# A change to a kernel

A Trainium2 kernel in raw Bass. Each change is traced through the code before it is run; then its result is given, and at the end why.

## The inputs

From the reference program:

~~~python
kernel_name = 'mk_metaformer_d2_conv_nchw256_r2_0f2673'
~~~

The reference program's inputs, by name, type and shape:

~~~text
x: float32 [2, 128, 48, 48]
L0_conv_qkv_w: float32 [384]
L0_conv_qkv_b: float32 [384]
L0_conv_out_w: float32 [128, 128]
L0_conv_pos_table: float32 [225, 8]
L0_ffn_router_w: float32 [8, 128]
L0_ffn_w1: float32 [8, 128, 128]
L0_ffn_b1: float32 [8, 128]
L0_ffn_w2: float32 [8, 128, 128]
L0_ffn_b2: float32 [8, 128]
L1_conv_W1: float32 [1, 1, 9, 1, 1]
L1_conv_W2: float32 [32, 1, 9, 9]
L1_conv_conv1_w: float32 [32, 128]
L1_conv_conv1_b: float32 [32]
L1_conv_conv2_w: float32 [128, 32]
L1_conv_conv2_b: float32 [128]
L1_conv_gn1_g: float32 [32]
L1_conv_gn1_b: float32 [32]
L1_conv_gnm_g: float32 [32]
L1_conv_gnm_b: float32 [32]
L1_conv_gn2_g: float32 [128]
L1_conv_gn2_b: float32 [128]
L1_ffn_gate_w: float32 [128, 16]
L1_ffn_gate_b: float32 [16]
L1_ffn_w1: float32 [16, 128, 256]
L1_ffn_w2: float32 [16, 128, 256]
L1_ffn_w3: float32 [16, 256, 128]
~~~

## The kernel

This version passes the check below. Parts that the changes do not touch are left out, as marked.

~~~python
import concourse.bass as bass
from concourse import mybir
from contextlib import ExitStack
def metaformer_program(nc, x_tok, params, consts, pos_bias, out_wT, conv1_wT, conv2_wT, w2_rows, w1_conv,
                       router_wT, gate_wT, gate_b, moe0_w1, moe0_w2, moe0_b1, moe0_b2, moe1_w12, moe1_w3, out):
    fp32 = mybir.dt.float32
    i32 = mybir.dt.int32
    ALU = mybir.AluOpType
    ACT = mybir.ActivationFunctionType
    AX = mybir.AxisListType.X
    ds = bass.ds
    P = 128
    NB = 2
    IMG = 48
    NT = IMG * IMG
    TT = NT // P
    HEADS, HD, WS, WK = 8, 16, 4, 8
    NW = IMG // WS
    HW_ = NW // 2
    STEPS = 2 * NW
    Q = WS * WS
    KEYS = WK * WK
    GRID = NW + 1
    GROW = GRID * Q
    TG = 3
    NG = TT // TG
    EX = (8, 16)
    RING = 4
    GW = 1
    BITS = 4
    J = -(-((2 * NT + (P - 1) * EX[1]) // P) // RING) * RING
    WORDS = J // RING
    EMAX = max(EX)
# ... lines 34 to 40 left out
    KX, KA = 9, 3
    names = {}
    ctx = ExitStack()
    with ctx:
        def sb(name, shape, dt=fp32):
            return ctx.enter_context(nc.sbuf_tensor(name, shape, dt))
        def S(name):
            if name not in names:
                names[name] = ctx.enter_context(nc.semaphore(name))
            return names[name]
# ... lines 51 to 54 left out
        comb_dram = [nc.dram_tensor(f"combine{b}", (NG * ROWS, P), fp32).ap() for b in range(NB)]
        XT = [sb(f"residual{b}", [P, TT, P]) for b in range(NB)]
        TN = [sb(f"normed{b}", [P, TT, P]) for b in range(NB)]
        QY = [sb(f"qy{b}", [P, NT]) for b in range(NB)]
        big = sb("padded_or_w12", [P, EX[1] * 512 + 4 * RING * P])
        KG = [big[:, b * GRID * GROW:(b + 1) * GRID * GROW].rearrange("p (y n) -> p y n", n=GROW) for b in range(NB)]
# ... lines 61 to 76 left out
        gath = sb("gathered_or_att", [P, 2 * TT * P])
        G = [gath[:, k * TT * P:(k + 1) * TT * P].rearrange("p (t c) -> p t c", c=P) for k in range(2)]
# ... lines 79 to 84 left out
        OS = [att2[:, (2 + h) * W:(3 + h) * W].rearrange("p (a h w q) -> p a h w q", a=2, h=2, q=Q) for h in range(2)]
        TOEP = sb("toeplitz", [P, KA * KX, P])
        CON = sb("consts", [P, 5 * P + HEADS // 2 + 2 + 32 + 7 * 32 + EMAX + J + TT + RING])
        IDN, TRI, ONE, G2, G8 = (CON[:, k * P:(k + 1) * P] for k in range(5))
        o = 5 * P
        HM, PAR, I32, DJ = CON[:, o:o + 4], CON[:, o + 4:o + 6], CON[:, o + 6:o + 38], CON[:, o + 38:o + 38 + 224]
        o += 38 + 224
        REV, JI, T128 = CON[:, o:o + EMAX], CON[:, o + EMAX:o + EMAX + J], CON[:, o + EMAX + J:o + EMAX + J + TT]
        o += EMAX + J + TT
        POW = CON[:, o:o + RING]
        PRM = sb("params", [P, 16])
        (QW, QB, KW, KB, VW, VB, C1B, N1G, N1B, NMG, NMB, C2B, N2G, N2B) = (PRM[:, k:k + 1] for k in range(14))
# ... lines 97 to 102 left out
        W2R = sb("conv_rows", [P, 12, KX])
        W1C = sb("conv_chan", [P, 9])
        BAND = sb("band", [P, 32])
        BND = sb("band_term", [P, 32])
# ... lines 107 to 111 left out
        STT = [sb(f"ln_stats{b}", [P, TT, 6]) for b in range(NB)]
        LNV = [sb(f"ln_values{k}", [P, 7, TT]) for k in range(2)]
        RT = sb("route", [P, 6, EMAX * TT])
        RS = sb("route_small", [P, 8, EMAX])
        RV = sb("route_rows", [P, 4, TT])
# ... lines 117 to 119 left out
        COMB = sb("combine", [P, NG, EX[0], TG])
        POS = [sb(f"slot{b}", [P, 2, TT], i32) for b in range(NB)]
        GATE = [sb(f"gate{b}", [P, 2, TT]) for b in range(NB)]
        o = 0
        def carve(n, width):
            nonlocal o
            views = [att2[:, o + k * width:o + (k + 1) * width] for k in range(n)]
            o += n * width
# ... lines 128 to 132 left out
        CMT = [a.rearrange("p (g n) -> p g n", n=P) for a in carve(NB, NG * P)]
# ... lines 134 to 136 left out
        XG, YG = ([big[:, o + (2 * k + h) * RING * P:o + (2 * k + h + 1) * RING * P].rearrange("p (r c) -> p r c", c=P)
                   for h in range(2)] for k in range(2))
        XS, YS = ([g[h][:, r, :] for h in range(2) for r in range(RING)] for g in (XG, YG))
# ... lines 140 to 142 left out
        def of_step(a, wy, hf):
            return a[:, :].rearrange("p (r w h q) -> p r w h q", w=HW_, h=2, q=Q)[:, wy, :, hf, :]
        def attend(step, n):
            def at(k):
                b, s = divmod(n - k, STEPS)
                return (n - k, b, s // 2) if 0 <= b < NB else None
            step(n % 2, at)
        block = ctx.enter_context(nc.Block())
        def groups(kind, *where):
            return [(kind, *where, g) for g in range(NG)]
        def every(start, step, pieces):
            return [(start + int(k * step), piece) for k, piece in enumerate(pieces)]
        def taps(b, first, last):
            return [("XT", b, m, min(m + 3, last)) for m in range(first, last, 3)]
        def normed(*ln):
            return [("LN", *ln), ("SQ", *ln), ("LV", *ln), *groups("LT", *ln)]
        def choice(l, b, first, last):
            return [("RC", l, b, k) for k in range(first, last)]
        def routing(l, b):
            return [*normed("LR", l, b), *groups("RT", l, b), ("LG", l, b), ("RC", l, b, 0), ("RE", l, b)]
        def beside(kind, first, last, pieces):
            marks = {}
            for n, piece in pieces:
                marks.setdefault(n, []).append(piece)
            assert all(first <= n < last for n in marks)
            for n in range(first, last):
# ... lines 169 to 186 stand in the diff
            (33, ("RX", 1)), *every(28, 4, groups("AN", "LR", 0, 1))])
        order += [("LN", "XL", 0)]
        order += beside("D", half + DLAG, DN + DLAG, [
            (52, ("SQ", "XL", 0)), (52, ("LV", "XL", 0)), *every(53, 1, groups("LT", "XL", 0)), *every(54, 1, groups("XG", 0)),
            *every(56, 2, groups("AN", "XL", 0)), (61, ("XC", 0)), (62, ("XCE", 0)), (62, ("GN", "XC", 0)), (65, ("GS", "XC", 0)), (67, ("GQ", "XC", 0)),
            (69, ("XCH", 0)), *every(71, 1, taps(0, 0, 54)), (89, ("GN", "XM", 0)), (91, ("GS", "XM", 0)), (93, ("GQ", "XM", 0)), (95, ("XMH", 0)),
            *every(96, 1, [("XU", 0, n) for n in range(4)])])
        order += [*normed("XL", 1), *[("XU", 0, n) for n in range(4, 8)], ("GN", "XU", 0), *groups("XG", 1), ("GS", "XU", 0), ("GQ", "XU", 0),
                  ("XC", 1), ("XCE", 1), ("GN", "XC", 1), ("GS", "XC", 1), ("GQ", "XC", 1), ("XCH", 1), *groups("XUH", 0),
                  *taps(1, 0, 9), *groups("XZ", 0), *groups("AN", "XL", 1), *taps(1, 9, 24), *routing(1, 0), *taps(1, 24, 54),
                  *choice(1, 0, 1, 6), ("GN", "XM", 1), ("GS", "XM", 1), ("RP", 0), ("GQ", "XM", 1), ("XMH", 1), ("RS", 0),
                  *[("XU", 1, n) for n in range(8)], ("GN", "XU", 1), ("GS", "XU", 1), ("GQ", "XU", 1), *groups("XUH", 1), *groups("XZ", 1),
                  *routing(1, 1), *choice(1, 1, 1, 6), ("RP", 1), ("RS", 1),
                  *[("M", b) for b in range(NB)], *[("F", b) for b in range(NB)]]
        group_no = {ph: k for k, ph in enumerate(ph for ph in order if ph[0] in ("LNA", "YA", "RT", "LG", "RX", "XG", "XZ"))}
        lns = [ph[1:] for ph in order if ph[0] == "LN"]
        gns = [ph[1:] for ph in order if ph[0] == "GN"]
        normed_by = {"LNA": ("LNA",), "XG": ("XL",), "RT": ("LR",)}
# ... lines 205 to 212 stand in the diff
            *ln, g = ph
            return ln[0] in ("LNA", "LR", "XL") and not (g % 2 == 0 and tuple(ln) in (("LNA", 0), ("LNA", 1), ("XL", 1), ("LR", 1, 0), ("LR", 1, 1)))
        lt_of = {k: [ph[1:] for ph in order if ph[0] == "LT" and on_act(*ph[1:]) == k] for k in (False, True)}
        def ln_set(ln):
            return LNV[lns.index(ln) % 2]
        def ln_wait(eng, *ph):
            k = on_act(*ph)
            eng.wait_ge(S("ln_done_act" if k else "ln_done_dve"), lt_of[k].index(ph) + 1)
        def ln_wait_all(eng, *ln):
            for k in (False, True):
                mine = [g for g in range(NG) if on_act(*ln, g) == k]
                if mine:
                    ln_wait(eng, *ln, mine[-1])
        def t_bank(n):
            return banks[t_banks[n]]
        def t_wait_full(eng, n):
            eng.wait_ge(S("t_full"), n + 1)
        def t_wait_read(eng, n):
            eng.wait_ge(S(f"t_read{t_banks[n]}"), t_turn[n] + 1)
        def t_wait_bank(eng, n):
            if t_turn[n]:
                eng.wait_ge(S(f"t_read{t_banks[n]}"), t_turn[n])
            if n >= behind_attention:
                eng.wait_ge(S("attn_y"), NB * NW)
        def t_wait_all_read(eng, *ph):
            last = [group_no[(*ph, g)] for g in range(NG)]
            for k in sorted({t_banks[n] for n in last}):
                t_wait_read(eng, max(n for n in last if t_banks[n] == k))
        def t_read(ins, n):
            ins.then_inc(S(f"t_read{t_banks[n]}"), 1)
        def normed_group(pe, *ph):
            kind, *where, b, g = ph
            ln_wait(pe, *normed_by[kind], *where, b, g)
            pe_group(pe, group_no[ph], [TN[b][:, g * TG + k, :] for k in range(TG)])
        def pe_group(pe, n, srcs):
            t_wait_bank(pe, n)
            for k, a in enumerate(srcs):
                ins = nc.tensor.transpose(t_bank(n)[:, k * P:(k + 1) * P], a, IDN)
# ... lines 251 to 255 left out
        def gn_cols(ph):
            name, b = ph
            return banks[{"XC": C1, "XM": TAP, "XU": UP}[name][b][0]][:, DG:DG + 2]
# ... lines 259 to 263 left out
        def gather_part(t):
            return t // TG if t < TT - 1 else NG
        def run(**phases):
            for name, *where in order:
                if name in phases:
                    phases[name](*where)
        def tile_groups(eng, b, step, lag, experts=True):
            E = EX[1]
# ... lines 272 to 289 left out
            n = J // RING
            turns = (n - 2) // 2
            group(0, 0, 0, first=True)
            group(1, 1, 1)
            with eng.Fori(1, turns + 1) as turn:
                for h in range(2):
                    group(turn * 2 + h, h, turn * 2 + h)
            for q in range(2 * turns + 2, n):
                group(q, q % 2, q)
            group(n, n % 2, None, last=True)
# ... lines 300 to 306 stand in the diff
                    sp.dma_start(BIAS[:, :], pos_bias).then_inc(S("consts_in"), 16)
                    sp.dma_start(OWT[:, :], out_wT).then_inc(S("consts_in"), 16)
            for dst, src in ((C1W, conv1_wT), (C2W, conv2_wT), (W1C, w1_conv), (RW[0], router_wT), (RW[1], gate_wT), (GB, gate_b)):
                sp.dma_start(dst[:, :], src).then_inc(S("small_in"), 16)
            sp.dma_start(W2R[:, :, :], w2_rows).then_inc(S("small_in"), 16)
            sp.dma_start(W1E[:, :, :], moe0_w1).then_inc(S("moe0_in"), 16)
            sp.dma_start(W2E[:, :, :], moe0_w2).then_inc(S("moe0_in"), 16)
            sp.dma_start(B1C[:, :], moe0_b1).then_inc(S("moe0_in"), 16)
            sp.dma_start(B2D[:, :], moe0_b2).then_inc(S("moe0_in"), 16)
            sp.dma_start(W3[:, :, :, :], moe1_w3).then_inc(S("moe1_in"), 16)
            def grid(b):
                return xv_dram[b].rearrange("(y x n) c -> y x n c", y=GRID, x=GRID)
            def windows_out(b):
                ln_wait_all(sp, "LNA", b)
                two = grid(b)[0:NW].rearrange("(g two) x n c -> two g x n c", two=2)
                tn = TN[b][:, :, :].rearrange("p (g k) c -> p k g c", k=TG)
                for k, half, x0, p0, p1 in ((0, 0, 0, 0, P), (1, 0, 8, 0, P // 2), (1, 1, 0, P // 2, P), (2, 1, 4, 0, P)):
                    dst = two[half][:, x0:x0 + (p1 - p0) // Q].rearrange("g x n c -> (x n) g c")
                    sp.dma_start(dst, tn[p0:p1, k]).then_inc(S(f"window_rows{b}"), 16)
            def window_right(b):
                v = grid(b)
                sp.wait_ge(S(f"window_rows{b}"), 64)
                right = v[0:NW].rearrange("y x (a e) c -> x y a e c", e=WS)
                for e in range(WS):
                    sp.dma_start(right[NW][:, :, e], right[NW - 1][:, :, WS - 1]).then_inc(S(f"window_right{b}"), 16)
            def window_bottom(b):
                sp.wait_ge(S(f"window_right{b}"), 16 * WS)
                rows = xv_dram[b].rearrange("(y x a f) c -> y x a (f c)", y=GRID, x=GRID, a=WS)
                sp.dma_start(rows[NW], rows[NW - 1][:, WS - 1:WS].broadcast_to([GRID, WS, WS * P])).then_inc(S(f"window_bottom{b}"), 16)
            def values(n):
                b, s = divmod(n, STEPS)
# ... lines 338 to 340 left out
                if s == STEPS - 2:
# ... lines 342 to 344 left out
                for yb in range(2):
                    src = grid(b)[row + yb][hf:hf + NW].rearrange("(n w x) q c -> w (x q) n c", w=2, x=2)
                    for wl in range(2):
                        p0 = KEYS * wl + 2 * Q * yb
                        sp.dma_start(VT[n % 4][p0:p0 + 2 * Q], src[wl]).then_inc(S(f"v_in{n % 4}"), 16)
# ... lines 350 to 353 left out
            def combine_rows(b):
                t_wait_read(sp, group_no[("RX", b)])
                sp.dma_start(comb_dram[b][0:P, :], CMS[:, 0:P]).then_inc(S(f"comb_stored{b}"), 16)
                sp.dma_start(comb_dram[b][P:NG * ROWS, :], CMS[0:NG * ROWS - P, P:2 * P]).then_inc(S(f"comb_stored{b}"), 16)
                sp.wait_ge(S(f"comb_stored{b}"), 32)
                sp.dma_start(CMT[b][0:ROWS, :, :], comb_dram[b].rearrange("(g r) p -> r g p", r=ROWS)).then_inc(S(f"comb_rows{b}"), 16)
            def gates(k):
                b, q = divmod(k, 2 * NG)
                if k >= 3:
                    sp.wait_ge(S("gated"), 4 * (k - 2))
                rows = comb_dram[b][q * 4 * TG:(q + 1) * 4 * TG, :].rearrange("r p -> (r p)")
                sp.dma_start(GB_[k % 3].rearrange("p e n -> p (e n)"), rows.unsqueeze(0).broadcast_to([P, 4 * DG])).then_inc(S(f"gates{k % 3}"), 16)
            def moe(b):
                n = J // RING
                ys = ys_dram[b].rearrange("(q r p) c -> q p r c", p=P, r=RING)
                def load(q, h, b=b):
# ... lines 370 to 372 left out
                    elif b:
# ... lines 374 to 378 left out
                def load_first(b):
                    sp.wait_ge(S(f"scattered{b}"), 16 * 2 * TT)
# ... lines 381 to 389 left out
                for q in range(2 * turns, n):
                    if q + 2 < n:
                        load(q + 2, q % 2)
                    elif q == n - 1 and b == 0:
# ... lines 394 to 397 left out
            for n in range(NB * STEPS):
# ... lines 399 to 408 left out
            sp.wait_ge(S("probs"), NB * STEPS)
            gates(0)
            sp.wait_ge(S("p_transposed"), NB * STEPS)
            gates(1)
            sp.wait_ge(S("weighed"), NB * STEPS)
            gates(2)
            sp.wait_ge(S("attn_y"), NB * NW)
            sp.wait_ge(S("scores"), NB * STEPS)
            for k in range(3, 4 * NG):
# ... lines 418 to 421 left out
                if k == 2 * NG - 1:
# ... lines 423 to 426 left out
            moe(0)
            moe(1)
            for b in range(NB):
                for g in range(NG):
                    sp.wait_ge(S("out_ready"), b * NG + g + 1)
                    sp.dma_start(out[b, :, g * TG:(g + 1) * TG, :], XT[b][:, g * TG:(g + 1) * TG, :]).then_inc(S("out_stored"), 16)
            sp.wait_ge(S("out_stored"), 16 * NB * NG)
        @block.gpsimd
        def _(pool):
# ... lines 436 to 459 stand in the diff
                out_ = QBD[n % 4].rearrange("p w (h q) -> p w h q", q=Q)
                nc.gpsimd.tensor_tensor(out_, of_step(QY[b], row, n % 2).unsqueeze(2).broadcast_to([P, HW_, HEADS // 2, Q]),
                                        HM.unsqueeze(1).unsqueeze(3).broadcast_to([P, HW_, HEADS // 2, Q]),
                                        ALU.mult).then_inc(S("qbd"), 1)
            def shift(n):
                hf = n % 2
                pool.wait_ge(S("maxed"), n + 1)
                sb_ = SB_[hf].rearrange("p (w k) -> p w k", k=KEYS)
                nc.gpsimd.tensor_tensor(sb_, sb_, MXS[:, hf, :].unsqueeze(2).broadcast_to([P, HW_, KEYS]), ALU.subtract).then_inc(S("shifted"), 1)
            def norm(n):
# ... lines 470 to 475 left out
                nc.gpsimd.tensor_tensor(pn, pe_, RRC[:, hf, :].unsqueeze(2).broadcast_to([P, HW_, KEYS]), ALU.mult).then_inc(S("probs"), 1)
            def att(hf, at):
# ... lines 478 to 486 left out
            def add_normed(*ph):
                *ln, g = ph
                b, tiles = ln[-1], slice(g * TG, (g + 1) * TG)
                ln_wait(pool, *ph)
                nc.gpsimd.tensor_tensor(XT[b][:, tiles, :], XT[b][:, tiles, :], TN[b][:, tiles, :], ALU.add).then_inc(S(f"normed_added{b}"), 1)
            def dense(n):
                if n < DN:
# ... lines 494 to 497 left out
                    nc.gpsimd.tensor_tensor(HB[n % DRING], HB[n % DRING], GB_[k % 3][:, n % 4, :], ALU.mult).then_inc(S("gated"), 1)
            def pad(b):
# ... lines 500 to 502 left out
            def scatter(b):
                pool.wait_ge(S(f"routed{b}"), 1)
                pool.wait_ge(S(f"sorted_zero{b}"), 16 * (J // RING))
                for t in range(TT):
                    for k in range(2):
                        nc.gpsimd.indirect_dma_start(xs_dram[b], bass.IndirectOffsetOnAxis(ap=POS[b][:, k, t:t + 1], axis=0),
                                                     TN[b][:, t, :], None).then_inc(S(f"scattered{b}"), 16)
            def gather(b):
                for h in range(2):
                    pool.wait_ge(S(f"ys_out{h}"), 16 * (b + 1) * through_buffer(h))
                if b == 0:
                    pool.wait_ge(S("gated"), DN)
                for t in range(TT):
                    if b and t % TG == 0:
                        pool.wait_ge(S("out_ready"), t // TG + 1)
                    for k in range(2):
# ... lines 519 to 525 stand in the diff
                hf = n % 2
                if n % STEPS == 0:
                    t_wait_all_read(pe, "LNA", b)
                pe.wait_ge(S("edge"), b + 1)
                pe.wait_ge(S("qbd"), n + 1)
                if n >= 2:
                    pe.wait_ge(S("biased"), n - 1)
                for w in range(HW_):
                    k0 = (2 * w + hf) * Q
                    for m in (slice(0, P // 2), slice(P // 2, P)):
                        ins = nc.tensor.matmul(banks[2 + hf][m, w * KEYS:(w + 1) * KEYS], QBD[n % 4][m, w, :],
                                               KG[b][m, row:row + 2, k0:k0 + 2 * Q], start=True, stop=True)
                ins.then_inc(S("scores"), 1)
            def transposes(n):
                hf = n % 2
# ... lines 541 to 558 left out
            def project(n, b, row):
                r = row + b * NW
# ... lines 561 to 563 left out
                for a in range(2):
                    ins = nc.tensor.matmul(banks[1][:, 0:NW * Q], OWP[:, a, :], OS[row % 2][:, a].rearrange("p h w q -> p (h w q)"),
                                           start=(a == 0), stop=(a == 1))
                ins.then_inc(S("projected"), 1)
            def att(hf, at):
# ... lines 569 to 578 left out
            def attended(b, g):
                pe.wait_ge(S("attn_y"), b * NW + 2 * g + 2)
                pe_group(pe, group_no[("YA", b, g)], [QY[b][:, (g * TG + k) * P:(g * TG + k + 1) * P] for k in range(TG)])
            def logits(l, b):
                E, n = EX[l], group_no[("LG", l, b)]
                if l == 0 and b == 0:
                    pe.wait_ge(S("small_in"), 16 * 7)
                t_wait_all_read(pe, "RT", l, b)
                t_wait_bank(pe, n)
                for t in range(TT):
                    ins = nc.tensor.matmul(t_bank(n)[:, t * E:(t + 1) * E], CM[b][:, t * P:(t + 1) * P], RW[l][:, :], start=True, stop=True)
                ins.then_inc(S("t_full"), 1)
            def comb_rows(b):
# ... lines 592 to 595 left out
                nc.tensor.transpose(t_bank(n)[:, 0:P], c[:, 0:P], IDN)
                nc.tensor.transpose(t_bank(n)[0:NG * ROWS - P, P:2 * P], c[:, P:NG * ROWS], IDN).then_inc(S("t_full"), 1)
            def dense(n):
                def hid(n):
                    b, m = divmod(n, NG * EX[0])
                    g, e = divmod(m, EX[0])
                    if n == 0:
                        pe.wait_ge(S("moe0_in"), 64)
                        pe.wait_ge(S("biased"), NB * STEPS)
                    if e == 0:
                        t_wait_read(pe, group_no[("RT", 0, b, g)])
# ... lines 607 to 610 left out
                def ym(n):
                    gg, e = divmod(n, EX[0])
                    b, g = divmod(gg, NG)
                    acc = banks[YBANK[gg % 2]]
                    pe.wait_ge(S("gated"), n + 1)
                    if e == 0:
                        if g == 0:
                            pe.wait_ge(S(f"comb_rows{b}"), 16)
                            pe.wait_ge(S("pt_out"), NB * STEPS)
# ... lines 620 to 622 left out
                    for t in range(TG):
                        ins = nc.tensor.matmul(acc[:, t * P:(t + 1) * P], HB[n % DRING][:, t * P:(t + 1) * P], W2E[:, e, :],
                                               start=False, stop=(e == EX[0] - 1 and t == TG - 1))
# ... lines 626 to 630 left out
            def route_b(b):
                E = EX[1]
                pe.wait_ge(S("chosen"), b + 1)
                nc.tensor.matmul(banks[6][:, 0:TT * E], TRI, RT[:, 5, 0:TT * E], start=True, stop=True)
                nc.tensor.matmul(banks[7][:, 0:TT * E], ONE, RT[:, 5, 0:TT * E], start=True, stop=True).then_inc(S("prefix"), 1)
            def moe(b):
                if b == 0:
                    pe.wait_ge(S("moe1_in"), 16 * (1 + EX[1] // 2))
                    for k in range(NB):
                        t_wait_all_read(pe, "RT", 1, k)
# ... lines 641 to 676 left out
            def group_stats(name, b):
                n, mat = gns.index((name, b)), G8 if name == "XU" else G2
# ... lines 679 to 682 left out
            def conv1(b):
                t_wait_all_read(pe, "XG", b)
                if b == 0:
                    pe.wait_ge(S("o_out"), NB * STEPS)
# ... lines 687 to 689 left out
                for hh in range(2):
                    for r in range(4):
                        ins = nc.tensor.matmul(banks[C1[b][hh]][32 * r:32 * r + 32, 0:HALF], C1W[:, :],
                                               xin[:, hh * NW * NW // 2:(hh + 1) * NW * NW // 2, r, :], start=True, stop=True)
                ins.then_inc(S("conv1"), 1)
            def taps(b, first, last):
                if first == 0:
                    pe.wait_ge(S("hp_ready"), b + 1)
                    if b == 0:
                        pe.wait_ge(S("toeplitz"), 4)
                    else:
                        pe.wait_ge(S("y_read"), NB * NG)
                for m in range(first, last):
                    hh, n = divmod(m, KA * KX)
                    a, kx = divmod(n, KX)
                    ins = nc.tensor.matmul(banks[TAP[b][hh]][:, 0:HALF], TOEP[:, n, :],
                                           HP[b][:, hh * NW // 2 + a:hh * NW // 2 + a + NW // 2, kx:kx + IMG],
                                           start=(n == 0), stop=(n == KA * KX - 1))
                if last == 2 * KA * KX:
# ... lines 709 to 720 left out
            def conv_sum(b, g):
                pe.wait_ge(S("z3_ready"), b * NG + g + 1)
                pe_group(pe, group_no[("XZ", b, g)], [QY[b][:, (g * TG + k) * P:(g * TG + k + 1) * P] for k in range(TG)])
            run(LNA=lambda *w: normed_group(pe, "LNA", *w), A=lambda n: attend(att, n), YA=attended, RT=lambda *w: normed_group(pe, "RT", *w), LG=logits, RX=comb_rows,
                D=dense, RP=route_b, M=moe, XG=lambda *w: normed_group(pe, "XG", *w), XC=conv1, XT=taps, GS=group_stats, XU=conv2, XZ=conv_sum)
        @block.scalar
        def _(act):
            def sqrt_of(*ph):
                act.wait_ge(S("ln_var"), lns.index(ph) + 1)
                lv = ln_set(ph)
                nc.scalar.activation(lv[:, 4, :], lv[:, 3, :], ACT.Sqrt).then_inc(S("ln_std"), 1)
            def normalize(*ph):
# ... lines 733 to 736 left out
                lv = ln_set(ln)
                act.wait_ge(S("ln_coef"), lns.index(ln) + 1)
                if ln == ("LR", 0, b):
                    act.wait_ge(S(f"window_rows{b}"), 64)
                for t in range(g * TG, (g + 1) * TG):
                    ins = nc.scalar.activation(TN[b][:, t, :], XT[b][:, t, :], ACT.Identity, bias=lv[:, 6, t:t + 1], scale=lv[:, 5, t:t + 1])
                ins.then_inc(S("ln_done_act"), 1)
            def evac(dst, *ph):
                n, g = group_no[ph], ph[-1]
                t_wait_full(act, n)
                t_read(nc.scalar.activation(dst[:, g * TG * P:(g + 1) * TG * P], t_bank(n)[:, 0:TG * P], ACT.Copy), n)
            def lna(b, g):
# ... lines 749 to 754 stand in the diff
                src = t_bank(n)[:, 0:TG * P]
                nc.scalar.activation(QY[b][:, g * TG * P:(g + 1) * TG * P], src, ACT.Identity, bias=QS[:, 1:2], scale=QS[:, 0:1]).then_inc(S("q_ready"), 1)
            def expo(n):
                hf = n % 2
                act.wait_ge(S("shifted"), n + 1)
                if n >= 2:
                    act.wait_ge(S("probs"), n - 1)
                nc.scalar.activation(PE_[hf], SB_[hf], ACT.Exp).then_inc(S("exps"), 1)
            def outs(n):
                hf = n % 2
                act.wait_ge(S("p_transposed"), n + 1)
                if n == 0:
# ... lines 767 to 773 left out
            def o_out(n, b, row):
                hf, r = n % 2, row + b * NW
# ... lines 776 to 778 left out
                nc.scalar.activation(OS[row % 2][:, :, hf].rearrange("p a w q -> p w a q"), banks[6 + hf][:, 0:192].rearrange("p (w a q) -> p w a q", a=2, q=Q),
                                     ACT.Identity, bias=VB, scale=VW).then_inc(S("o_out"), 1)
            def y_out(b, row):
                act.wait_ge(S("projected"), row + 1 + b * NW)
                nc.scalar.activation(QY[b][:, :].rearrange("p (r w h q) -> p r w h q", w=HW_, h=2, q=Q)[:, row].rearrange("p w h q -> p h w q"),
                                     banks[1][:, 0:NW * Q].rearrange("p (h w q) -> p h w q", h=2, q=Q), ACT.Copy).then_inc(S("attn_y"), 1)
            def att(hf, at):
# ... lines 786 to 793 left out
            def logit_exp(l, b):
# ... lines 795 to 798 left out
                nc.scalar.activation(RT[:, 1, 0:TT * EX[l]], RT[:, 0, 0:TT * EX[l]], ACT.Exp).then_inc(S("logit_exp"), 1)
            def dense(n):
# ... lines 801 to 806 left out
            def moe(b):
# ... lines 808 to 817 left out
                def tail(j, r, h):
                    act.wait_ge(S("y_full1"), j + 1 + b * J)
                    ys_free(act, b, j, r, h)
                    nc.scalar.activation(YS[h * RING + r], banks[6 + r % 2][:, 0:P], ACT.Copy).then_inc(S("y_ready"), 1)
# ... lines 822 to 830 left out
            def gn_sqrt(name, b):
                gv, n = GVB[b], gns.index((name, b))
                act.wait_ge(S("gn_var"), n + 1)
                nc.scalar.activation(gv[:, 6:7], gv[:, 5:6], ACT.Sqrt).then_inc(S("gn_std"), 1)
            def gn_coef(name, b):
                act.wait_ge(S("gn_coef"), gns.index((name, b)) + 1)
# ... lines 837 to 843 left out
            def conv_padded(b):
                norm = gn_coef("XC", b)
                act.wait_ge(S("pad_zero"), b + 1)
                for hh in range(2):
                    ins = nc.scalar.activation(HP[b][:, 1 + hh * NW // 2:1 + (hh + 1) * NW // 2, 4:4 + IMG],
# ... lines 849 to 855 left out
            def conv2(b, n):
                cm = CM[b][:, :].rearrange("p (n y x) -> p n y x", y=WS, x=WS)
                r, hh = divmod(n, 2)
                act.wait_ge(S("up"), b * 8 + n + 1)
                nc.scalar.activation(cm[:, hh * NW * NW // 2:(hh + 1) * NW * NW // 2, r, :],
                                     banks[UP[b][n % len(UP[b])]][:, 0:HALF].rearrange("p (n x) -> p n x", x=WS),
                                     ACT.Identity, bias=C2B).then_inc(S("up_out"), 1)
            def conv_out(b, g):
                norm = gn_coef("XU", b)
                cols = slice(g * DG, (g + 1) * DG)
                nc.scalar.activation(QY[b][:, cols], CM[b][:, cols], ACT.Relu, **norm).then_inc(S("z3_ready"), 1)
            def route_a(l, b, g):
# ... lines 868 to 874 stand in the diff
        def _(dve):
            chain = [0]
            def link(ins):
                chain[0] += 1
                ins.then_inc(S("dve_chain"), 1)
                dve.wait_ge(S("dve_chain"), chain[0])
            tt, ts = nc.vector.tensor_tensor, nc.vector.tensor_scalar
            def tile_stats(b, g):
                for t in range(g * TG, (g + 1) * TG):
                    ins = nc.vector.bn_stats(STT[b][:, t, :], XT[b][:, t, :])
                if g == NG - 1:
                    link(ins)
            def layer_norm(*ph):
                b, eps = ph[-1], 1e-5 if ph[0] == "LR" else 1e-6
                n, lv = lns.index(ph), ln_set(ph)
# ... lines 890 to 892 left out
                tt(lv[:, 0, :], me, mo, ALU.add)
                tt(lv[:, 1, :], me, mo, ALU.subtract)
                link(tt(lv[:, 2, :], ve, vo, ALU.add))
                ts(lv[:, 0, :], lv[:, 0, :], 0.5, None, ALU.mult)
                link(tt(lv[:, 1, :], lv[:, 1, :], lv[:, 1, :], ALU.mult))
                link(nc.vector.scalar_tensor_tensor(lv[:, 3, :], lv[:, 1, :], float(P // 4), lv[:, 2, :], ALU.mult, ALU.add))
                ts(lv[:, 3, :], lv[:, 3, :], 1.0 / P, eps, ALU.mult, ALU.add).then_inc(S("ln_var"), 1)
            def coefficients(*ph):
                lv = ln_set(ph)
                dve.wait_ge(S("ln_std"), lns.index(ph) + 1)
                link(nc.vector.reciprocal(lv[:, 5, :], lv[:, 4, :]))
                nc.vector.scalar_tensor_tensor(lv[:, 6, :], lv[:, 0, :], -1.0, lv[:, 5, :], ALU.mult, ALU.mult).then_inc(S("ln_coef"), 1)
            def normalize(*ph):
                *ln, g = ph
                b, lv = ln[-1], ln_set(tuple(ln))
                if on_act(*ph):
                    return
                for t in range(g * TG, (g + 1) * TG):
                    ins = ts(TN[b][:, t, :], XT[b][:, t, :], lv[:, 0, t:t + 1], lv[:, 5, t:t + 1], ALU.subtract, ALU.mult)
                ins.then_inc(S("ln_done_dve"), 1)
            def prepare():
                dve.wait_ge(S("consts_in"), 64)
                ts(QS[:, 0:1], QW, HD ** -0.5, None, ALU.mult)
                ts(QS[:, 1:2], QB, HD ** -0.5, None, ALU.mult).then_inc(S("q_scaled"), 1)
                for a in range(2):
# ... lines 918 to 931 stand in the diff
                right = KG[k].rearrange("p y (x a e) -> p x y a e", a=WS, e=WS)
                link(nc.vector.tensor_copy(right[:, NW, 0:NW], right[:, NW - 1, 0:NW, :, WS - 1:WS].broadcast_to([P, NW, WS, WS])))
                rows = KG[k].rearrange("p y (x a e) -> p y a x e", a=WS, e=WS)
                nc.vector.tensor_copy(rows[:, NW], rows[:, NW - 1, WS - 1:WS].broadcast_to([P, WS, GRID, WS])).then_inc(S("edge"), 1)
            def three(ap):
                return ap.rearrange("p (w k) -> p w k", k=KEYS)
            def top(n):
                hf = n % 2
                dve.wait_ge(S("scores"), n + 1)
                if n >= 2:
                    dve.wait_ge(S("exps"), n - 1)
                tt(three(SB_[hf]), three(banks[2 + hf][:, 0:W]), BIAS[:, :].unsqueeze(1).broadcast_to([P, HW_, KEYS]), ALU.add).then_inc(S("biased"), 1)
                dve.wait_ge(S("biased"), n + 1)
                nc.vector.tensor_reduce(MXS[:, hf, :], three(SB_[hf]), AX, ALU.max).then_inc(S("maxed"), 1)
            def sums(n):
                hf = n % 2
                dve.wait_ge(S("exps"), n + 1)
                nc.vector.tensor_reduce(RSM[:, hf, :], three(PE_[hf]), AX, ALU.add).then_inc(S("summed"), 1)
# ... lines 950 to 953 left out
            def att(hf, at):
# ... lines 955 to 958 left out
            def add_group(m, b, g):
                t_wait_full(dve, m)
                xt = XT[b][:, g * TG:(g + 1) * TG, :]
                t_read(tt(xt, xt, t_bank(m)[:, 0:TG * P].rearrange("p (t c) -> p t c", c=P), ALU.add), m)
            def attended(b, g):
                add_group(group_no[("YA", b, g)], b, g)
            def attended_stats(b, g):
                t_wait_read(dve, group_no[("YA", b, g)])
                tile_stats(b, g)
            def route_views(l):
                E = EX[l]
                return (lambda k: RT[:, k, 0:TT * E].rearrange("p (t e) -> p t e", e=E), [RV[:, k, :] for k in range(4)],
                        lambda v: v.unsqueeze(2).broadcast_to([P, TT, E]), lambda v: v.unsqueeze(1).broadcast_to([P, TT, E]))
            def choose(l, b, piece):
                E, n = EX[l], l * NB + b
                c = TT * E
                row, v, over_e, over_t = route_views(l)
                if piece == 0:
                    m = group_no[("LG", l, b)]
                    t_wait_full(dve, m)
                    lg = t_bank(m)[:, 0:c].rearrange("p (t e) -> p t e", e=E)
                    if l == 0:
                        link(nc.vector.tensor_reduce(v[0], lg, AX, ALU.max))
                        t_read(tt(row(0), lg, over_e(v[0]), ALU.subtract), m)
                    else:
                        t_read(tt(row(0), lg, over_t(GB[:, :]), ALU.add), m)
# ... lines 985 to 987 left out
                if piece == 1:
                    dve.wait_ge(S("logit_exp"), n + 1)
                    link(nc.vector.tensor_reduce(v[0], row(1), AX, ALU.add))
                    link(nc.vector.reciprocal(v[1], v[0]))
                    link(tt(row(1), row(1), over_e(v[1]), ALU.mult))
                if piece in (2, 3):
# ... lines 994 to 996 left out
                    link(tt(row(0), row(0), over_t(REV[:, 0:E]), ALU.mult))
                    link(nc.vector.tensor_reduce(v[2], row(0), AX, ALU.max))
                    link(tt(row(2 + k), row(0), over_e(v[2]), ALU.is_equal))
                    if k == 0:
                        link(nc.vector.scalar_tensor_tensor(row(1), row(2), -2.0, row(1), ALU.mult, ALU.add))
                if piece == 4:
                    if l:
                        tt(row(5), row(2), row(3), ALU.add).then_inc(S("chosen"), 1)
                    link(tt(v[2], v[0], v[1], ALU.add))
# ... lines 1006 to 1008 left out
                    tt(GATE[b][:, 0, :], v[0], v[3], ALU.mult)
                    ins = tt(GATE[b][:, 1, :], v[1], v[3], ALU.mult)
                    if l == 0:
                        link(ins)
                if piece == 5 and l == 0:
                    tt(row(0), row(2), over_e(GATE[b][:, 0, :]), ALU.mult)
                    link(tt(row(1), row(3), over_e(GATE[b][:, 1, :]), ALU.mult))
                    parts = [RT[:, k, 0:c].rearrange("p (g t e) -> p g t e", e=E, t=TG) for k in range(2)]
                    tt(COMB[:, :, :, :].rearrange("p g e t -> p g t e"), parts[0], parts[1], ALU.add).then_inc(S("comb_set"), 1)
            def comb_rows(b):
                m = group_no[("RX", b)]
                t_wait_full(dve, m)
                if b:
                    dve.wait_ge(S("comb_stored0"), 32)
                n = NG * ROWS - P
                link(nc.vector.tensor_copy(CMS[:, 0:P], t_bank(m)[:, 0:P]))
                t_read(nc.vector.tensor_copy(CMS[0:n, P:2 * P], t_bank(m)[0:n, P:2 * P]), m)
            def dense(n):
                if n >= DLAG and (n - DLAG) % EX[0] == EX[0] - 1:
                    added((n - DLAG) // EX[0])
            def added(gg):
                b, g = divmod(gg, NG)
                dve.wait_ge(S(f"normed_added{b}"), g + 1)
                dve.wait_ge(S("y_used"), EX[0] * (gg + 1))
                xt = XT[b][:, g * TG:(g + 1) * TG, :]
                tt(xt, xt, banks[YBANK[gg % 2]][:, 0:DG].rearrange("p (t c) -> p t c", c=P), ALU.add).then_inc(S("y_read"), 1)
# ... lines 1035 to 1037 left out
                if g == NG - 1:
                    dve.wait_ge(S("y_read"), gg + 1)
                    tile_stats(b, g)
            def slots(b):
                l, E = 1, EX[1]
                c = TT * E
                row, v, over_e, over_t = route_views(l)
                dve.wait_ge(S("prefix"), b + 1)
                tot = RT[:, 0, 0:c].rearrange("p (e t) -> p e t", t=TT)
                one = RT[:, 1, 0:c].rearrange("p (e t) -> p e t", t=TT)
                nc.vector.memset(RT[:, 1, 0:c], 1.0).then_inc(S("dve_chain"), 1)
# ... lines 1049 to 1051 left out
                link(nc.vector.tensor_tensor_scan(RT[:, 4, 0:c], RT[:, 1, 0:c], RT[:, 0, 0:c], 0.0, ALU.mult, ALU.add))
                run_ = RT[:, 4, 0:c].rearrange("p (e t) -> p e t", t=TT)
                cnt, nt, st, en = (RS[:, k, 0:E] for k in range(4))
                nc.vector.tensor_copy(cnt, run_[:, :, TT - 1])
                link(tt(tot, run_, tot, ALU.subtract))
                tmp = RT[:, 1, 0:c].rearrange("p (e t) -> p e t", t=TT)
                link(tt(tmp, cnt.unsqueeze(2).broadcast_to([P, E, TT]), T128.unsqueeze(1).broadcast_to([P, E, TT]), ALU.is_gt))
                link(nc.vector.tensor_reduce(nt, tmp, AX, ALU.add))
# ... lines 1060 to 1081 left out
            def moe(b):
# ... lines 1083 to 1087 left out
                def first(j, r):
# ... lines 1089 to 1091 left out
                    tt(HID[r][:, :], SG[r % 2][:, :], banks[2 + r % 2][:, 256:512], ALU.mult).then_inc(S("hid1"), 1)
# ... lines 1093 to 1104 left out
            def combine(b):
                for g in range(NG):
                    for part in range(g, g + (2 if g == NG - 1 else 1)):
                        tiles = [t for t in range(g * TG, (g + 1) * TG) if gather_part(t) == part]
                        dve.wait_ge(S(f"gathered{part}"), 16 * 2 * len(tiles) * (b + 1))
                        for k in range(2):
                            for t in tiles:
                                ins = nc.vector.scalar_tensor_tensor(XT[b][:, t, :], G[k][:, t, :], GATE[b][:, k, t:t + 1], XT[b][:, t, :], ALU.mult, ALU.add)
# ... lines 1113 to 1115 left out
            def gn(ph, chunks, gamma, beta):
# ... lines 1117 to 1123 left out
                tt(gv[:, 1:2], gv[:, 4:5], gv[:, 3:4], ALU.add).then_inc(S("gn_in"), 1)
# ... lines 1125 to 1129 left out
                ts(gv[:, 5:6], gv[:, 5:6], 1e-5, None, ALU.add).then_inc(S("gn_var"), 1)
# ... lines 1131 to 1146 left out
            def conv_sum(b, g):
                if g == 0:
                    dve.wait_ge(S(f"normed_added{b}"), 2 * NG)
# ... lines 1150 to 1156 left out
def constants():
    import numpy as np
    P, E, J, TT = 128, 16, 52, 18
# ... lines 1160 to 1169 left out
def kernel(**inputs):
# ... lines 1171 to 1175 left out
    P = 128
# ... lines 1177 to 1183 left out
    index = ((qi - 4 * ky - ty + 7) * 15 + (qj - 4 * kx - tx + 7)).reshape(16, 64)
# ... lines 1185 to 1207 left out
    for name in arrays:
        arrays[name] = np.ascontiguousarray(arrays[name])
        args.append(nc.dram_tensor("in_" + name, arrays[name].shape, _mybir.dt.from_np(arrays[name].dtype), kind="ExternalInput").ap())
    args.append(nc.dram_tensor("out", (2, P, 18, P), _mybir.dt.float32, kind="ExternalOutput").ap())
# ... lines 1212 to 1215 left out
~~~

## The check

Each version is built for the chip and then run in the instruction-level simulator with its race detector on. The run must end, and the outputs must be finite and agree with the reference within bounds. A version can fail by a data race, a semaphore race, a deadlock, NaN or inf, wrong values, a read of memory that it has not written, or a refusal by the build. The simulator fills memory that was never written with NaN and refuses most reads of bytes that still belong to an earlier tile. The race detector takes semaphore waits and drains, with what follows from them, as order. Queue order serves between TensorE's matmuls and transposes, except in the row-tile case below; on another engine it does not order a compute instruction's write after an earlier compute instruction's read, whatever the distance. It also counts as data races, when nothing orders them, two engines on one PSUM bank and 32-partition quadrant, reads included; two matmuls from different row tiles of one tiling mode into one bank and quadrant; and two Pool instructions in which different Q7 cores both read or both write the same 16 partitions, the cores being counted from each operand's start partition. A wait on an engine's compute instruction covers its earlier compute instructions. Most reads of SBUF or PSUM bytes last written under another tensor's name are refused, padding included.

## Change 1, to the kernel above

~~~diff
--- before.py
+++ after.py
@@ -169,18 +169,17 @@
                 yield (kind, n)
                 yield from marks.get(n, ())
         half, shared = DN // 2, NB * STEPS
-        order = [("PRE",), *groups("ST", 0), ("LN", "LNA", 0), ("SQ", "LNA", 0), *groups("ST", 1)[:3], ("LV", "LNA", 0), *groups("LT", "LNA", 0),
-                 *groups("ST", 1)[3:], ("LN", "LNA", 1)]
+        order = [*groups("ST", 0), ("LN", "LNA", 0), ("PRE",), ("SQ", "LNA", 0), *groups("ST", 1)[:2], ("LV", "LNA", 0), *groups("LT", "LNA", 0)]
         for g in range(NG):
             order += [("LNA", 0, g), ("KE", 0, g)]
-        order += [("SQ", "LNA", 1), ("EDGE", 0), ("LV", "LNA", 1), *groups("LT", "LNA", 1)]
+        order += [("EDGE", 0), *groups("ST", 1)[2:], ("LN", "LNA", 1), ("SQ", "LNA", 1), ("LV", "LNA", 1), *groups("LT", "LNA", 1)]
         order += beside("A", 0, shared + 8, [
             *every(3, 3, groups("LNA", 1)), *every(3, 3, groups("KE", 1)), (20, ("EDGE", 1)),
             *every(12, 4, groups("YA", 0)), *every(13, 4, groups("YS", 0)),
             (34, ("LN", "LR", 0, 0)), (34, ("SQ", "LR", 0, 0)), (35, ("LV", "LR", 0, 0)), *every(36, 1, groups("LT", "LR", 0, 0)),
             *every(37, 1.5, groups("RT", 0, 0)), (46, ("LG", 0, 0)), (47, ("RC", 0, 0, 0)), (47, ("RE", 0, 0)), *every(48, 1, choice(0, 0, 1, 6)),
             (53, ("RX", 0)), *every(36, 4, groups("YA", 1)[:5]), *every(37, 4, groups("YS", 1)[:5])])
-        order += [("YA", 1, NG - 1), ("YS", 1, NG - 1), ("LN", "LR", 0, 1)]
+        order += [("TO",), ("YA", 1, NG - 1), ("YS", 1, NG - 1), ("LN", "LR", 0, 1)]
         order += beside("D", 0, half + DLAG, [
             (3, ("SQ", "LR", 0, 1)), (3, ("LV", "LR", 0, 1)), *every(5, 2, groups("LT", "LR", 0, 1)), *every(7, 2, groups("RT", 0, 1)),
             *every(2, 4, groups("AN", "LR", 0, 0)), (19, ("LG", 0, 1)), (20, ("RC", 0, 1, 0)), (21, ("RE", 0, 1)), *every(22, 1, choice(0, 1, 1, 6)),
@@ -205,8 +204,8 @@
         first_a, last_a = order.index(("A", 0)), order.index(("A", shared + 7))
         in_attention = [first_a < order.index(ph) < last_a for ph in group_no]
         t_banks = []
-        for inside in in_attention:
-            t_banks.append(0 if inside or not t_banks else 1 - t_banks[-1])
+        for n, inside in enumerate(in_attention):
+            t_banks.append(n if n < NG else 0 if inside else 1 - t_banks[-1])
         t_turn = [t_banks[:n].count(k) for n, k in enumerate(t_banks)]
         behind_attention = max(n for n, inside in enumerate(in_attention) if inside) + 1
         def on_act(*ph):
@@ -300,7 +299,9 @@
         @block.sync
         def _(sp):
             for b in range(NB):
-                sp.dma_start(XT[b][:, :, :], x_tok[b]).then_inc(S(f"x_in{b}"), 16)
+                width = TG if b == 0 else TT
+                for t in range(0, TT, width):
+                    sp.dma_start(XT[b][:, t:t + width, :], x_tok[b][:, t:t + width, :]).then_inc(S(f"x_in{b}{t // width}"), 16)
                 if b == 0:
                     sp.dma_start(CON[:, :], consts).then_inc(S("consts_in"), 16)
                     sp.dma_start(PRM[:, :], params).then_inc(S("consts_in"), 16)
@@ -436,24 +437,26 @@
             nc.gpsimd.memset(ZER[:, :], 0.0).then_inc(S("zeros_set"), 1)
             nc.gpsimd.memset(HP[0][:, :, :], 0.0).then_inc(S("pad_zero"), 1)
             nc.gpsimd.memset(PTB, 0.0).then_inc(S("pt_zero"), 1)
-            pool.wait_ge(S("consts_in"), 64)
-            pool.wait_ge(S("small_in"), 16 * 7)
-            for a in range(KA):
+            def toeplitz():
+                pool.wait_ge(S("consts_in"), 64)
+                pool.wait_ge(S("small_in"), 16 * 7)
+                for a in range(KA):
+                    for r in range(4):
+                        nc.gpsimd.tensor_tensor(TOEP[:, a * KX:(a + 1) * KX, 32 * r:32 * r + 32], I32.unsqueeze(1).broadcast_to([P, KX, 32]),
+                                                W2R[:, 4 * a - r + 3, :].unsqueeze(2).broadcast_to([P, KX, 32]), ALU.mult)
+                nc.gpsimd.tensor_scalar(BAND[:, :], DJ[:, 0:32], W1C[:, 1:2], None, ALU.mult).then_inc(S("band"), 1)
+                for j in range(1, 7):
+                    nc.gpsimd.tensor_scalar(BND[:, :], DJ[:, 32 * j:32 * j + 32], W1C[:, j + 1:j + 2], None, ALU.mult).then_inc(S("band"), 1)
+                    pool.wait_ge(S("band"), 2 * j)
+                    nc.gpsimd.tensor_tensor(BAND[:, :], BAND[:, :], BND[:, :], ALU.add).then_inc(S("band"), 1)
+                    pool.wait_ge(S("band"), 2 * j + 1)
                 for r in range(4):
-                    nc.gpsimd.tensor_tensor(TOEP[:, a * KX:(a + 1) * KX, 32 * r:32 * r + 32], I32.unsqueeze(1).broadcast_to([P, KX, 32]),
-                                            W2R[:, 4 * a - r + 3, :].unsqueeze(2).broadcast_to([P, KX, 32]), ALU.mult)
-            nc.gpsimd.tensor_scalar(BAND[:, :], DJ[:, 0:32], W1C[:, 1:2], None, ALU.mult).then_inc(S("band"), 1)
-            for j in range(1, 7):
-                nc.gpsimd.tensor_scalar(BND[:, :], DJ[:, 32 * j:32 * j + 32], W1C[:, j + 1:j + 2], None, ALU.mult).then_inc(S("band"), 1)
-                pool.wait_ge(S("band"), 2 * j)
-                nc.gpsimd.tensor_tensor(BAND[:, :], BAND[:, :], BND[:, :], ALU.add).then_inc(S("band"), 1)
-                pool.wait_ge(S("band"), 2 * j + 1)
-            for r in range(4):
-                blk = TOEP[32 * r:32 * r + 32, KX + KX // 2, 32 * r:32 * r + 32]
-                nc.gpsimd.tensor_tensor(blk, blk, BAND[32 * r:32 * r + 32, :], ALU.add).then_inc(S("toeplitz"), 1)
-                pool.wait_ge(S("toeplitz"), r + 1)
+                    blk = TOEP[32 * r:32 * r + 32, KX + KX // 2, 32 * r:32 * r + 32]
+                    nc.gpsimd.tensor_tensor(blk, blk, BAND[32 * r:32 * r + 32, :], ALU.add).then_inc(S("toeplitz"), 1)
+                    pool.wait_ge(S("toeplitz"), r + 1)
             def queries(n, b, row):
                 if n % STEPS == 0:
+                    pool.wait_ge(S("consts_in"), 64)
                     pool.wait_ge(S("q_ready"), NG * (b + 1))
                 if n >= 4:
                     pool.wait_ge(S("scores"), n - 3)
@@ -519,7 +522,7 @@
                         nc.gpsimd.indirect_dma_start(G[k][:, t, :], None, ys_dram[b],
                                                      bass.IndirectOffsetOnAxis(ap=POS[b][:, k, t:t + 1], axis=0)
                                                      ).then_inc(S(f"gathered{gather_part(t)}"), 16)
-            run(A=lambda n: attend(att, n), AN=add_normed, D=dense, XC=pad, RS=scatter, F=gather)
+            run(A=lambda n: attend(att, n), TO=toeplitz, AN=add_normed, D=dense, XC=pad, RS=scatter, F=gather)
         @block.tensor
         def _(pe):
             def scores(n, b, row):
@@ -749,6 +752,7 @@
                 if b == 1:
                     return
                 if g == 0:
+                    act.wait_ge(S("consts_in"), 64)
                     act.wait_ge(S("q_scaled"), 1)
                 n = group_no[("LNA", b, g)]
                 t_wait_full(act, n)
@@ -868,7 +872,7 @@
                 if l == 1:
                     act.wait_ge(S("z3_ready"), (b + 1) * NG)
                 evac(CM[b], "RT", l, b, g)
-            act.wait_ge(S("consts_in"), 64)
+            nc.scalar.preload_act_table(ACT.Sqrt)
             run(SQ=sqrt_of, LT=normalize, LNA=lna, A=lambda n: attend(att, n), RT=route_a, RE=logit_exp, D=dense, M=moe,
                 XG=lambda b, g: evac(QY[b], "XG", b, g), XCE=conv1, GQ=gn_sqrt, XCH=conv_padded, XMH=conv_mid, XU=conv2, XUH=conv_out)
         @block.vector
@@ -918,14 +922,14 @@
                     ins = ts(OWP[:, a, :], OWT[:, :], PAR[:, a:a + 1], None, ALU.mult)
                 link(ins)
             def first_stats(b, g):
-                dve.wait_ge(S(f"x_in{b}"), 16)
+                dve.wait_ge(S(f"x_in{b}{0 if b else g}"), 16)
                 tile_stats(b, g)
             def keys(b, g):
                 n = group_no[("LNA", b, g)]
+                t_wait_full(dve, n)
                 if b == 1:
-                    t_wait_full(dve, n)
                     ts(QY[b][:, g * TG * P:(g + 1) * TG * P], t_bank(n)[:, 0:TG * P], QS[:, 0:1], QS[:, 1:2], ALU.mult, ALU.add).then_inc(S("q_ready"), 1)
-                dve.wait_ge(S("q_ready"), b * NG + g + 1)
+                    dve.wait_ge(S("q_ready"), b * NG + g + 1)
                 t_read(ts(KG[b][:, 2 * g:2 * g + 2, 0:NW * Q], t_bank(n)[:, 0:TG * P].rearrange("p (v n) -> p v n", v=2), KW, KB, ALU.mult, ALU.add), n)
             def edges(k):
                 t_wait_all_read(dve, "LNA", k)
~~~

### Trace

**Step 1. The diff, hunk by hunk.**
- `order`: `PRE` moves behind `ST 0` and `("LN","LNA",0)`. `ST 1` is split into `[:2]` before `LV` and `[2:]` after `("EDGE",0)`. `("LN","LNA",1)` goes behind that, and `("TO",)` is new after attention.
- `t_banks`: groups n = 0..5 take banks 0..5 instead of alternating. This touches semaphores `t_read0`..`t_read5`.
- sync: `XT[0]` is loaded in six DMAs of 3 tiles on `x_in00`..`x_in05`, and `XT[1]` in one on `x_in10`.
- gpsimd: the Toeplitz build becomes `toeplitz()`, run at `TO`. `queries` gains a `consts_in` wait at n = 0 and n = STEPS.
- gpsimd `run`: gains `TO=toeplitz`.
- scalar `lna`: gains a `consts_in` wait at g = 0.
- scalar head: the `consts_in` wait goes and `preload_act_table(ACT.Sqrt)` comes.
- vector: `first_stats` waits on the new names. In `keys`, `t_wait_full` applies to both b, and the `q_ready` wait applies only to b = 1.

**Step 2. x_in semaphores.** For b = 0, t = 0, 3, .., 15 and `t // 3` = 0..5, so the names are `x_in00`..`x_in05` at 16 each. For b = 1 the only t is 0, giving `x_in10`. `first_stats(0, g)` waits `x_in0g >= 16` and reads tiles 3g..3g+2, exactly that DMA's tiles. `first_stats(1, g)` waits `x_in10`. ACT reads `XT[0]` in `normalize` only after `ln_coef`, which DVE posts after all six `ST` phases and therefore after all six waits. One DMA per semaphore leaves no ambiguous count. This closes on the `f"x_in{b}{0 if b else g}"` line.

**Step 3. Does the new order deadlock at the head?** DVE runs ST 0 (6), LN, PRE, ST 1 (2), LV, LT, then (KE 0 g), EDGE 0, ST 1 (4), LN 1, LV 1, LT 1. ACT runs SQ 0, LT 0, LNA 0 g, SQ 1, LT 1. `sqrt_of` waits `ln_var >= 1`, posted at DVE's LN 0. DVE's LV waits `ln_std >= 1`, posted by that sqrt. `lna(0,0)` waits `q_scaled >= 1`, posted in `prepare`, which precedes LV on DVE. `prepare` waits only for `consts_in` DMAs and, through `link`, for its own `dve_chain` increment. `ln_var >= 2` comes from LN 1, after KE 0; KE 0 needs only `t_full`. No cycle appears. `link` at `g == NG - 1` still stands before each LN, since `groups("ST",1)[2:]` ends in g = 5.

**Step 4. Constants for ACT without its head wait.** Before `lna(0,0)` ACT runs only SQ and LT, which read `LNV` and `XT`. `lna` then waits `consts_in >= 64` itself, and all later uses of `VB`, `VW`, `C2B` follow on that queue. On Pool, `HM` is first read in `queries(0)`, behind its new wait.

**Step 5. Moved Toeplitz build.** `TOEP`, `BAND` and `BND` are separate tensors. The PE's first read is in `taps(0, 0, ..)`, which waits `toeplitz >= 4`. Those increments now come at `TO`, after Pool's attention work and before its `D` work. `toeplitz` itself waits only for input DMAs and its own increments, so PE's later wait can be met. The `BND` rewrite at j + 1 sits behind `band >= 2j + 1`, which covers the add that read it.

**Step 6. Banks 0..5 for the first groups.** For n = 0..5 `t_turn` is 0, so `t_wait_bank` does not wait. For n = 6 (LNA 1 g 0, inside attention, bank 0) `t_turn` = 1 and it waits `t_read0 >= 1`, the DVE read of n = 0. Is ACT's read of bank 0 also finished by then? PE reaches n = 6 after `scores(0)`, which waits `qbd >= 1`; `queries(0)` waits `q_ready >= 6`, thus all six ACT reads. The same chain covers banks 2 and 3 before the first scores, and `t_wait_all_read(pe, "LNA", 0)` covers DVE's reads over six semaphores. Reuse of these banks is ordered for both readers.

**Step 7. The two readers of one bank at b = 0.** Does anything order ACT and DVE while both read the same group? ACT in `lna(0, g)`: `t_wait_full(act, n)`, then `activation(QY[b].., src, ACT.Identity, ..)` with `src = t_bank(n)[:, 0:TG * P]`, incrementing `q_ready`. DVE in `keys(0, g)`: `t_wait_full(dve, n)`, skip the `if b == 1` body, then `ts(KG[b].., t_bank(n)[:, 0:TG * P]..)`, incrementing `t_read{n}`.

g = 0: n = 0, bank 0. PE's transposes bring `t_full` to 1. ACT's wait `t_full >= 1` and DVE's wait `t_full >= 1` open together, and both read columns 0..383 of bank 0 over 128 partitions.

g = 3: n = 3, bank 3, both wait `t_full >= 4`. g = 5: n = 5, bank 5, both wait `t_full >= 6`. The pattern is the same.

Before the change, `dve.wait_ge(S("q_ready"), b * NG + g + 1)` made DVE wait for ACT's read of g. That wait now sits inside `if b == 1:`, where it orders DVE against its own increment.

**Step 8. Could another wait order them?** In the ACT direction, `lna` waits on `consts_in` and `q_scaled` (g = 0) and `t_full`. `q_scaled` is posted in `prepare`, before any KE, so it places nothing after a DVE bank read. No ACT wait on `t_read` or on DVE work after `prepare` and `ln_coef` stands between. In the DVE direction, between LT and KE 0 g there are only `t_full` waits, incremented by PE; PE's early groups wait on `ln_done_*`, which ACT posts for its normalize and not for its bank read. ACT `lna(0, g)` and DVE `keys(0, g)` are therefore unordered for all six groups. Distinct banks per group separate different g, not these two reads of one g.

The Trainium skill's PSUM page says that two different engines on one bank and quadrant collide, ScalarE read against VectorE read included, with wrong data for the readers; the check counts this as a data race.

**Step 9. The b = 1 branch.** ACT returns at once from `lna`. DVE reads bank 0 for `QY[1]`, waits its own `q_ready`, then reads again and posts `t_read`. One engine reads, so there is no conflict.

**Step 10. `preload_act_table`.** It has no tensor operand. The Trainium skill states that a table load is a real ACT instruction; whether the builder accepts this call is not shown, and nothing printed speaks against it.

**Step 11. Weighing.** The loads, the moved Toeplitz build, constants waits and bank reuse are each closed by a named line. The removed ordering in `keys` for b = 0 leaves ACT and DVE reading one PSUM bank with no order, released by the same `t_full` value. It occurs at the first group, ahead of attention, and does not depend on any omitted line. The forecast is a data race reported on PSUM bank 0 between the query activation and the key `tensor_scalar`.

Verdict before the run: it fails with a data race (chance of passing: 4 in 100).

### Result

The version failed with a data race.

~~~text
PsumBankConflict: PSUM bank conflict (core 0): Activation READ(bank0) and the earlier DVE READ(bank0) both use PSUM bank 0, partitions 0-31, and nothing orders them: the earlier instruction is DVE instruction #47 and engine Activation is only synchronized with DVE instructions through #40.
Prior Instruction I-7769 : DVE TensorScalarPtr wait:S[t_full]>=1 out=[dt.float32@padded_or_w12_set:[[10240, 128], [208, 2], [1, 192]]] in=[dt.float32@bank0_set:[[512, 128], [1, 384]], dt.float32@params_set+2:[[16, 128], [1, 1]], dt.float32@params_set+3:[[16, 128], [1, 1]]] op0=AluOpType.mult reverse0=False op1=AluOpType.add reverse1=False apply_transpose=False is_tensor_scalar_addr=False is_scalar_tensor_tensor=False is_tensor_tensor_scan=False negate_second_output=False  update:S[t_read0]++1
Current Instruction I-6151 : ACT Activation wait:S[t_full]>=1 out=[dt.float32@qy0_set:[[2304, 128], [1, 384]]] in=[dt.float32@bank0_set:[[512, 128], [1, 384]], dt.float32@q_scaled_set+1:[[2, 128], [1, 1]], dt.float32@q_scaled_set:[[2, 128], [1, 1]], 0] func=ActivationFunctionType.Identity  update:S[q_ready]++1
~~~

## Trying a fix

Step 7 found this fault: bank 0, both instructions waiting `t_full` >= 1, DVE posting `t_read0`, Activation posting `q_ready`. The repair must order both reads for b = 0; waiting on `q_ready` in DVE also keeps `t_read` meaning that both engines have finished.

~~~diff
--- before.py
+++ after.py
@@ -930,5 +930,5 @@
                 if b == 1:
                     ts(QY[b][:, g * TG * P:(g + 1) * TG * P], t_bank(n)[:, 0:TG * P], QS[:, 0:1], QS[:, 1:2], ALU.mult, ALU.add).then_inc(S("q_ready"), 1)
-                    dve.wait_ge(S("q_ready"), b * NG + g + 1)
+                dve.wait_ge(S("q_ready"), b * NG + g + 1)
                 t_read(ts(KG[b][:, 2 * g:2 * g + 2, 0:NW * Q], t_bank(n)[:, 0:TG * P].rearrange("p (v n) -> p v n", v=2), KW, KB, ALU.mult, ALU.add), n)
             def edges(k):
~~~

Each b = 0 key read now follows the query read of its group, and DVE's later `q_ready` increments follow all six from Activation. No cycle arises: `lna(0, g)` needs `t_full`, `consts_in` and `q_scaled`, all posted without any key read. For b = 1 the wait stays as it was. The remaining risk is a second fault that the early stop hid, in the bank reuse or the moved Toeplitz build; their printed waits look complete. Chance of passing: 88 in 100.

The patched version passed the check.

The pass confirms that the restored wait cures the race in the simulator with its race detector; the patched version was not run on a chip. The patch gives up one overlap: DVE may no longer read a b = 0 group while ACT reads it, though ACT may go on to the next bank. The six loads, the spread banks and the moved `toeplitz()` remain, but no run tested any of these hunks alone.

## Why change 1 failed

The deciding rule is in the message: two engines' accesses to one PSUM bank and quadrant, here a ScalarE read and a VectorE read, are a conflict when nothing orders them; the Trainium skill's PSUM page says that such reads at the same time raise `PSUM_COLLISION` and mostly return wrong data. Before the change the unconditional `q_ready` wait in `keys` protected these lines. On a chip the two reads of a group can overlap, since one `t_full` count releases both; this was not run on one.

The trace in hindsight. Steps 7 and 8 decided it, and their conclusion stands. One false wording is in step 8: "`ln_done_*`, which ACT posts for its normalize". For `LNA` 0, `on_act` is true only for g = 1, 3, 5; g = 0, 2, 4 are posted by DVE on `ln_done_dve`. Those increments precede DVE's key reads, so they order nothing behind those reads. Recounted and correct: six `x_in0` semaphores at 16 each, and `t_turn` = 1 at n = 6. Step 10's doubt about `preload_act_table` is settled as far as the build and the simulator go, since the patched version keeps the call and passed. Steps 3 and 6, and the try's statement that `t_full` is posted without any key read, rested partly on left-out lines, among them the end of `pe_group` and PE's `att`; the patched version ran to its end, so no deadlock stood at the head.

To carry over. When a change moves a semaphore wait into a branch, list for each remaining path which two engines access one PSUM bank and 32-partition quadrant, reads included, and check that something besides a common producer's count orders those accesses.
